# Overlapping the expert scatters: separate spare rows per tile in the plane buffer and one completion semaphore per output slot

A Trainium2 kernel in raw Bass, reviewed for correctness before it was run.

## The reference

~~~python
import numpy as np
import jax
import jax.numpy as jnp
def _softmax(x, axis=-1):
    return jax.nn.softmax(x, axis=axis)
def _gelu(x):
    return jax.nn.gelu(x, approximate=True)
def _silu(x):
    return jax.nn.silu(x)
def _sigmoid(x):
    return jax.nn.sigmoid(x)
def _layernorm(x, axis=-1, eps=1e-05):
    m = jnp.mean(x, axis=axis, keepdims=True)
    v = jnp.var(x, axis=axis, keepdims=True)
    return (x - m) / jnp.sqrt(v + eps)
def _scatter_add(tgt, idx, src, axis=0):
    return tgt.at[idx].add(src)
def _segment_sum(src, seg, n):
    return jax.ops.segment_sum(src, seg, n)
kernel_name = 'mk_seq_preln_d2_jaxref_r8_32ae03'
def setup_inputs(seed: int=0):
    np.random.seed(seed)
    _w = jnp.asarray
    def _L0_attn_setup():
        import jax, jax.numpy as jnp
        import numpy as np
        B, T, FEATS, HEAD = (2, 256, 256, 16)
        DIM_HEAD = FEATS // HEAD
        EPS = float(jnp.finfo(jnp.float32).eps)
        def _rms_norm(u, g):
            return u * jax.lax.rsqrt(jnp.mean(u * u, axis=-1, keepdims=True) + EPS) * g
        key = jax.random.key(seed)
        kx, kw = jax.random.split(key)
        x = jax.random.normal(kx, (B, T, FEATS), dtype=jnp.float32)
        W = jax.random.normal(kw, (FEATS, FEATS), dtype=jnp.float32) / np.sqrt(FEATS)
        g1 = jnp.ones((DIM_HEAD,), dtype=jnp.float32)
        g2 = jnp.ones((DIM_HEAD,), dtype=jnp.float32)
        g3 = jnp.ones((DIM_HEAD,), dtype=jnp.float32)
        return {'x': x, 'W': W, 'g1': g1, 'g2': g2, 'g3': g3}
    _L0_attn_in = _L0_attn_setup()
    def _L0_ffn_setup():
        import jax, jax.numpy as jnp
        import numpy as np
        B, S, D = (2, 512, 256)
        H = 512
        HS = H // 2
        E = 4
        TOPK = 2
        SCALE = 0.02
        def _swiglu(xt, wu, wg, wd):
            return jax.nn.silu(xt @ wu.T) * (xt @ wg.T) @ wd.T
        key = jax.random.key(seed)
        ks = jax.random.split(key, 8)
        return {'x': jax.random.normal(ks[0], (B, S, D), dtype=jnp.float32), 'gate_w': jax.random.normal(ks[1], (E, D), dtype=jnp.float32) * SCALE, 'w1': jax.random.normal(ks[2], (E, H, D), dtype=jnp.float32) * SCALE, 'w3': jax.random.normal(ks[3], (E, H, D), dtype=jnp.float32) * SCALE, 'w2': jax.random.normal(ks[4], (E, D, H), dtype=jnp.float32) * SCALE, 'sw1': jax.random.normal(ks[5], (HS, D), dtype=jnp.float32) * SCALE, 'sw3': jax.random.normal(ks[6], (HS, D), dtype=jnp.float32) * SCALE, 'sw2': jax.random.normal(ks[7], (D, HS), dtype=jnp.float32) * SCALE}
    _L0_ffn_in = _L0_ffn_setup()
    def _L1_attn_setup():
        import jax, jax.numpy as jnp
        import numpy as np
        B, T, D = (4, 512, 256)
        LAYER_ID, N_LAYERS = (0, 12)
        LN_EPS = 1e-05
        def _wkv(w, u, k, v):
            Bb, Tt, Dd = k.shape
            neg_ew = -jnp.exp(w)
            def step(carry, kv):
                aa, bb, pp = carry
                kt, vt = kv
                qt = jnp.maximum(pp, kt + u)
                e1 = jnp.exp(pp - qt)
                e2 = jnp.exp(kt + u - qt)
                out = (e1 * aa + e2 * vt) / (e1 * bb + e2)
                pp_new = jnp.maximum(pp + neg_ew, kt)
                f1 = jnp.exp(pp - pp_new)
                f2 = jnp.exp(kt - pp_new)
                return ((f1 * aa + f2 * vt, f1 * bb + f2, pp_new), out)
            init = (jnp.zeros((Bb, Dd), k.dtype), jnp.zeros((Bb, Dd), k.dtype), jnp.full((Bb, Dd), -1e+38, k.dtype))
            kT = jnp.swapaxes(k, 0, 1)
            vT = jnp.swapaxes(v, 0, 1)
            _, outT = jax.lax.scan(step, init, (kT, vT))
            return jnp.swapaxes(outT, 0, 1)
        key = jax.random.key(seed)
        ks = jax.random.split(key, 9)
        s = 0.02
        x = jax.random.normal(ks[0], (B, T, D), jnp.float32)
        Wk = jax.random.normal(ks[1], (D, D), jnp.float32) * s
        Wv = jax.random.normal(ks[2], (D, D), jnp.float32) * s
        Wr = jax.random.normal(ks[3], (D, D), jnp.float32) * s
        Wo = jax.random.normal(ks[4], (D, D), jnp.float32) * s
        tm_k = jax.random.uniform(ks[5], (1, 1, D), jnp.float32)
        tm_v = jax.random.uniform(ks[6], (1, 1, D), jnp.float32)
        tm_r = jax.random.uniform(ks[7], (1, 1, D), jnp.float32)
        ratio_0_to_1 = LAYER_ID / max(N_LAYERS - 1, 1)
        ratio_1_to_almost_0 = 1.0 - LAYER_ID / N_LAYERS
        i = jnp.arange(D, dtype=jnp.float32)
        time_decay = -5.0 + 8.0 * (i / (D - 1)) ** (0.7 + 1.3 * ratio_0_to_1)
        zigzag = (jnp.arange(D) % 3 - 1).astype(jnp.float32) * ratio_1_to_almost_0
        time_first = jnp.full((D,), jnp.log(jnp.float32(0.3))) + zigzag
        ln_g = jnp.ones((D,), jnp.float32)
        ln_b = jnp.zeros((D,), jnp.float32)
        return {'x': x, 'Wk': Wk, 'Wv': Wv, 'Wr': Wr, 'Wo': Wo, 'tm_k': tm_k, 'tm_v': tm_v, 'tm_r': tm_r, 'time_decay': time_decay, 'time_first': time_first, 'ln_g': ln_g, 'ln_b': ln_b}
    _L1_attn_in = _L1_attn_setup()
    def _L1_ffn_setup():
        import jax, jax.numpy as jnp
        import numpy as np
        NUM_EXPERTS = 8
        TOP_K = 2
        key = jax.random.key(seed)
        ks = jax.random.split(key, 7)
        B, S, H, I, E = (4, 256, 256, 256, NUM_EXPERTS)
        sc = 0.02
        return {'hidden_states': jax.random.normal(ks[0], (B, S, H), dtype=jnp.float32), 'gate_w': jax.random.normal(ks[1], (E, H), dtype=jnp.float32) * sc, 'gate_b': jax.random.normal(ks[2], (E,), dtype=jnp.float32) * sc, 'w1': jax.random.normal(ks[3], (E, 2 * I, H), dtype=jnp.float32) * sc, 'b1': jax.random.normal(ks[4], (E, 2 * I), dtype=jnp.float32) * sc, 'w2': jax.random.normal(ks[5], (E, H, I), dtype=jnp.float32) * sc, 'b2': jax.random.normal(ks[6], (E, H), dtype=jnp.float32) * sc}
    _L1_ffn_in = _L1_ffn_setup()
    _d = {'L0_attn_x': _L0_attn_in['x'], 'L0_attn_W': _L0_attn_in['W'], 'L0_attn_g1': _L0_attn_in['g1'], 'L0_attn_g2': _L0_attn_in['g2'], 'L0_attn_g3': _L0_attn_in['g3'], 'L0_ffn_gate_w': _L0_ffn_in['gate_w'], 'L0_ffn_w1': _L0_ffn_in['w1'], 'L0_ffn_w3': _L0_ffn_in['w3'], 'L0_ffn_w2': _L0_ffn_in['w2'], 'L0_ffn_sw1': _L0_ffn_in['sw1'], 'L0_ffn_sw3': _L0_ffn_in['sw3'], 'L0_ffn_sw2': _L0_ffn_in['sw2'], 'L1_attn_Wk': _L1_attn_in['Wk'], 'L1_attn_Wv': _L1_attn_in['Wv'], 'L1_attn_Wr': _L1_attn_in['Wr'], 'L1_attn_Wo': _L1_attn_in['Wo'], 'L1_attn_tm_k': _L1_attn_in['tm_k'], 'L1_attn_tm_v': _L1_attn_in['tm_v'], 'L1_attn_tm_r': _L1_attn_in['tm_r'], 'L1_attn_time_decay': _L1_attn_in['time_decay'], 'L1_attn_time_first': _L1_attn_in['time_first'], 'L1_attn_ln_g': _L1_attn_in['ln_g'], 'L1_attn_ln_b': _L1_attn_in['ln_b'], 'L1_ffn_gate_w': _L1_ffn_in['gate_w'], 'L1_ffn_gate_b': _L1_ffn_in['gate_b'], 'L1_ffn_w1': _L1_ffn_in['w1'], 'L1_ffn_b1': _L1_ffn_in['b1'], 'L1_ffn_w2': _L1_ffn_in['w2'], 'L1_ffn_b2': _L1_ffn_in['b2']}
    _x0 = _d['L0_attn_x']
    _d['L0_attn_x'] = jax.random.normal(jax.random.fold_in(jax.random.key(seed), 1), (8, 256, 256), dtype=_x0.dtype)
    del _x0
    return _d
def reference(L0_attn_x, L0_attn_W, L0_attn_g1, L0_attn_g2, L0_attn_g3, L0_ffn_gate_w, L0_ffn_w1, L0_ffn_w3, L0_ffn_w2, L0_ffn_sw1, L0_ffn_sw3, L0_ffn_sw2, L1_attn_Wk, L1_attn_Wv, L1_attn_Wr, L1_attn_Wo, L1_attn_tm_k, L1_attn_tm_v, L1_attn_tm_r, L1_attn_time_decay, L1_attn_time_first, L1_attn_ln_g, L1_attn_ln_b, L1_ffn_gate_w, L1_ffn_gate_b, L1_ffn_w1, L1_ffn_b1, L1_ffn_w2, L1_ffn_b2):
    def _L0_attn_ref(x, W, g1, g2, g3):
        import jax, jax.numpy as jnp
        import numpy as np
        B, T, FEATS, HEAD = (2, 256, 256, 16)
        DIM_HEAD = FEATS // HEAD
        EPS = float(jnp.finfo(jnp.float32).eps)
        def _rms_norm(u, g):
            return u * jax.lax.rsqrt(jnp.mean(u * u, axis=-1, keepdims=True) + EPS) * g
        Bb, Tt, C = x.shape
        sqrt_d = jnp.asarray(DIM_HEAD ** 0.5, dtype=x.dtype)
        w = (x @ W.T).reshape(Bb, Tt, HEAD, DIM_HEAD).transpose(0, 2, 1, 3)
        q = _rms_norm(w, g1)
        k = _rms_norm(w, g2)
        v = _rms_norm(w, g3)
        att = jnp.einsum('bhid,bhjd->bhij', q, k) / sqrt_d
        score = jax.nn.softmax(att, axis=-1) + jax.nn.softmax(att, axis=-2)
        y = jnp.einsum('bhij,bhjd->bihd', score, v).reshape(Bb, Tt, C)
        return y @ W
    def _L0_ffn_ref(x, gate_w, w1, w3, w2, sw1, sw3, sw2):
        import jax, jax.numpy as jnp
        import numpy as np
        B, S, D = (2, 512, 256)
        H = 512
        HS = H // 2
        E = 4
        TOPK = 2
        SCALE = 0.02
        def _swiglu(xt, wu, wg, wd):
            return jax.nn.silu(xt @ wu.T) * (xt @ wg.T) @ wd.T
        orig_shape = x.shape
        xt = x.reshape(-1, orig_shape[-1])
        T = xt.shape[0]
        logits = xt @ gate_w.T
        probs = jax.nn.softmax(logits, axis=-1)
        topk_weight, topk_idx = jax.lax.top_k(probs, TOPK)
        rows = jnp.arange(T)[:, None]
        combine = jnp.zeros((T, E), dtype=x.dtype).at[rows, topk_idx].add(topk_weight)
        y = jnp.zeros_like(xt)
        for e in range(E):
            y = y + combine[:, e:e + 1] * _swiglu(xt, w1[e], w3[e], w2[e])
        y = y + _swiglu(xt, sw1, sw3, sw2)
        return y.reshape(orig_shape)
    def _L1_attn_ref(x, Wk, Wv, Wr, Wo, tm_k, tm_v, tm_r, time_decay, time_first, ln_g, ln_b):
        import jax, jax.numpy as jnp
        import numpy as np
        B, T, D = (4, 512, 256)
        LAYER_ID, N_LAYERS = (0, 12)
        LN_EPS = 1e-05
        def _wkv(w, u, k, v):
            Bb, Tt, Dd = k.shape
            neg_ew = -jnp.exp(w)
            def step(carry, kv):
                aa, bb, pp = carry
                kt, vt = kv
                qt = jnp.maximum(pp, kt + u)
                e1 = jnp.exp(pp - qt)
                e2 = jnp.exp(kt + u - qt)
                out = (e1 * aa + e2 * vt) / (e1 * bb + e2)
                pp_new = jnp.maximum(pp + neg_ew, kt)
                f1 = jnp.exp(pp - pp_new)
                f2 = jnp.exp(kt - pp_new)
                return ((f1 * aa + f2 * vt, f1 * bb + f2, pp_new), out)
            init = (jnp.zeros((Bb, Dd), k.dtype), jnp.zeros((Bb, Dd), k.dtype), jnp.full((Bb, Dd), -1e+38, k.dtype))
            kT = jnp.swapaxes(k, 0, 1)
            vT = jnp.swapaxes(v, 0, 1)
            _, outT = jax.lax.scan(step, init, (kT, vT))
            return jnp.swapaxes(outT, 0, 1)
        xs = jnp.pad(x, ((0, 0), (1, 0), (0, 0)))[:, :-1, :]
        xk = x * tm_k + xs * (1.0 - tm_k)
        xv = x * tm_v + xs * (1.0 - tm_v)
        xr = x * tm_r + xs * (1.0 - tm_r)
        k = jnp.einsum('btd,ed->bte', xk, Wk)
        v = jnp.einsum('btd,ed->bte', xv, Wv)
        r = jax.nn.sigmoid(jnp.einsum('btd,ed->bte', xr, Wr))
        wkv = _wkv(time_decay, time_first, k, v)
        mu = jnp.mean(wkv, axis=-1, keepdims=True)
        var = jnp.mean(jnp.square(wkv - mu), axis=-1, keepdims=True)
        ln = (wkv - mu) * jax.lax.rsqrt(var + LN_EPS) * ln_g + ln_b
        rwkv = r * ln
        return jnp.einsum('btd,ed->bte', rwkv, Wo)
    def _L1_ffn_ref(hidden_states, gate_w, gate_b, w1, b1, w2, b2):
        import jax, jax.numpy as jnp
        import numpy as np
        NUM_EXPERTS = 8
        TOP_K = 2
        B, S, H = hidden_states.shape
        x = hidden_states.reshape(-1, H)
        logits = x @ gate_w.T + gate_b
        top_vals, top_idx = jax.lax.top_k(logits, TOP_K)
        routing = jax.nn.softmax(top_vals.astype(jnp.float32), axis=-1).astype(x.dtype)
        out = jnp.zeros_like(x)
        E = w1.shape[0]
        for e in range(E):
            h = x @ w1[e].T + b1[e]
            x_glu = h[:, 0::2]
            x_lin = h[:, 1::2]
            y = x_glu * jax.nn.sigmoid(1.702 * x_glu) * (x_lin + 1.0)
            ye = y @ w2[e].T + b2[e]
            we = jnp.sum(routing * (top_idx == e), axis=-1)
            out = out + ye * we[:, None]
        return out.reshape(B, S, H)
    x = L0_attn_x
    x = x + _L0_attn_ref(_layernorm(x, axis=-1), L0_attn_W, L0_attn_g1, L0_attn_g2, L0_attn_g3)
    x = x + _L0_ffn_ref(_layernorm(x, axis=-1), L0_ffn_gate_w, L0_ffn_w1, L0_ffn_w3, L0_ffn_w2, L0_ffn_sw1, L0_ffn_sw3, L0_ffn_sw2)
    x = x + _L1_attn_ref(_layernorm(x, axis=-1), L1_attn_Wk, L1_attn_Wv, L1_attn_Wr, L1_attn_Wo, L1_attn_tm_k, L1_attn_tm_v, L1_attn_tm_r, L1_attn_time_decay, L1_attn_time_first, L1_attn_ln_g, L1_attn_ln_b)
    x = x + _L1_ffn_ref(_layernorm(x, axis=-1), L1_ffn_gate_w, L1_ffn_gate_b, L1_ffn_w1, L1_ffn_b1, L1_ffn_w2, L1_ffn_b2)
    return x
_drawn_inputs = setup_inputs
def setup_inputs(seed=0):
    import zlib
    import numpy as np
    out = dict(_drawn_inputs(seed))
    spreads = {'L0_attn_g1': (1.0, 0.2),
     'L0_attn_g2': (1.0, 0.2),
     'L0_attn_g3': (1.0, 0.2),
     'L1_attn_ln_g': (1.0, 0.6),
     'L1_attn_ln_b': (0.0, 0.8)}
    factors = {'L0_ffn_gate_w': 8.0,
     'L0_ffn_w1': 8.0,
     'L0_ffn_w3': 8.0,
     'L0_ffn_w2': 8.0,
     'L0_ffn_sw1': 6.039,
     'L0_ffn_sw3': 5.949,
     'L0_ffn_sw2': 6.0,
     'L1_attn_Wk': 2.711,
     'L1_attn_Wr': 4.589,
     'L1_attn_tm_k': 8.0,
     'L1_attn_tm_v': 5.875,
     'L1_attn_tm_r': 8.0,
     'L1_attn_time_decay': 8.0,
     'L1_attn_time_first': 8.0,
     'L1_ffn_gate_w': 2.669,
     'L1_ffn_gate_b': 8.0,
     'L1_ffn_b1': 8.0,
     'L1_ffn_b2': 7.046}
    for name, (base, spread) in spreads.items():
        noise = np.random.default_rng([zlib.crc32(name.encode()), seed]).standard_normal(out[name].shape)
        drawn = base * np.exp(spread * noise) if base else spread * noise
        out[name] = jnp.asarray(drawn.astype(out[name].dtype))
    for name, factor in factors.items():
        out[name] = (out[name] * factor).astype(out[name].dtype)
    return out
~~~

## The kernel before

This version passed the check below.

Parts that the change does not touch are left out, as marked.

~~~python
from contextlib import ExitStack, contextmanager
import numpy as np
import concourse.bass as bass
from concourse import mybir
ALU = mybir.AluOpType
ACT = mybir.ActivationFunctionType
F32 = mybir.dt.float32
F32R = mybir.dt.float32r
AX_X = mybir.AxisListType.X
P = 128
B, T, D = 8, 256, 256
TOK = B * T
NT = TOK // P
KB = D // P
S = T // P
NH, DH = 16, 16
NP = NH // 2
LN_EPS = 1e-5
RMS_EPS = 1.1920928955078125e-07
def f32(ap):
    return ap.bitcast(F32)
def at_least(eng, semaphore, value):
# ... lines 23 to 38 left out
def shared_memory(nc, ctx):
    m = Names()
    sb = lambda name, shape, dt=F32: ctx.enter_context(nc.sbuf_tensor(name, shape, dt))
# ... lines 42 to 56 left out
    m.banks = ctx.enter_context(nc.psum_tensor("banks", [P, 8, 512], F32))
    return m
def setup_phase(nc, m, A, ctx):
    I32 = mybir.dt.int32
    ints = {n: ctx.enter_context(nc.sbuf_tensor(f"int_{n}", [P, w], I32)) for n, w in
            (("count_up", P), ("group_starts", NT), ("token", 2 * NT), ("neg_row", 1), ("f0", 4), ("f1", 8))}
    iota_done = nc.alloc_semaphore("iota_done")
    upper_ready = nc.alloc_semaphore("upper_ready")
    x_here, id_zero, id_ready, half_ready, bn_done, aggr_done, eps_done, rstd_done = (
        nc.alloc_semaphore(n) for n in
# ... lines 67 to 75 left out
    def _(pool):
# ... lines 77 to 83 left out
        pool.affine_select(out=m.upper[:], in_=m.ones[:], compare_op=ALU.is_ge, fill=0.0, base=-1,
                           pattern=[[1, P]], channel_multiplier=-1).then_inc(upper_ready, 1)
        pool.iota(ints["count_up"][:], [[1, P]], base=0, channel_multiplier=0).then_inc(iota_done, 1)
        pool.iota(ints["group_starts"][:], [[P, NT]], base=0, channel_multiplier=0).then_inc(iota_done, 1)
        pool.iota(ints["token"][:], [[0, 2], [P, NT]], base=-TOK, channel_multiplier=1).then_inc(iota_done, 1)
        pool.iota(ints["neg_row"][:], [[0, 1]], base=0, channel_multiplier=-1).then_inc(iota_done, 1)
        pool.iota(ints["f0"][:], [[1, 4]], base=-4, channel_multiplier=0).then_inc(iota_done, 1)
        pool.iota(ints["f1"][:], [[1, 8]], base=-8, channel_multiplier=0).then_inc(iota_done, 1)
# ... lines 92 to 95 left out
    def _(dve):
# ... lines 97 to 107 left out
        aggregate(dve, m, aggr_done)
        dve.tensor_scalar(m.var_eps[:], m.mv[:, :, 1], LN_EPS, None, ALU.add).then_inc(eps_done, 1)
def attention_phase(nc, m, A, ctx):
    SMALL_BOUND = 60.0
    NQ, QH = 4, 4
    NB = QH * S
    SUMS_ON_DVE = NB - S
    I32 = mybir.dt.int32
    sb = lambda name, shape, dt=F32: ctx.enter_context(nc.sbuf_tensor(f"a_{name}", shape, dt))
    sem = lambda name: nc.alloc_semaphore(f"a_{name}")
# ... lines 118 to 254 left out
    def _(sp):
        sp.dma_start(wt[:], A["L0_attn_WT"].rearrange("(k p) n -> p k n", p=P)).then_inc(loaded, 16)
        for g, name in ((g1, "L0_attn_g1"), (g2, "L0_attn_g2")):
            sp.dma_start(g[:], A[name].rearrange("(o d) -> o d", o=1).broadcast_to([P, DH])).then_inc(loaded, 16)
        sp.dma_start(g_cols[:], A["L0_attn_g_cols"]).then_inc(loaded, 16)
        sp.dma_start(w_stage[:], A["L0_attn_W"].rearrange("(k p) n -> p k n", p=P)).then_inc(loaded, 16)
# ... lines 261 to 367 left out
    def _(act):
        class Act(Work):
# ... lines 370 to 386 left out
            def exps(self, n):
# ... lines 388 to 390 left out
                def exp(j, summed):
                    i, s = j // S, j % S
                    return act.activation(
                        ebuf[:, n % 3, j, :], scores[:, i, s, :], ACT.Exp,
                        bias=neg_max[:, n % 2, j:j + 1] if self.maxima else 0.0,
                        accum_out=ssum[:, b % 2, NB * p + j:NB * p + j + 1] if summed else None)
                if self.maxima:
                    act.wait_ge(max_ready, n + 1)
# ... lines 399 to 425 left out
    def _(dve):
        class Dve(Work):
# ... lines 428 to 434 left out
            def root(self, b):
                dve.wait_ge(ms_in, b + 1)
                at_least(dve, rr_ready, b)
                dve.tensor_scalar(ms_eps[:], early[:, 0:S * NH], RMS_EPS, None, ALU.add).then_inc(ms_ready, 1)
            def scale_u(self, b):
                dve.wait_ge(rr_in, b + 1)
# ... lines 441 to 449 left out
            def exps(self, n):
                if self.maxima:
# ... lines 452 to 455 left out
                    dve.wait_ge(max_found, n + 1)
                    dve.tensor_scalar(neg_max[:, n % 2, :], row_max[:, n % 2, :], -1.0, None, ALU.mult).then_inc(max_ready, 1)
            def sums(self, n):
                b, p = n // NQ, n % NQ
# ... lines 460 to 462 left out
            def ratio(self, n):
# ... lines 464 to 473 left out
                r = rs[:, b % 2, here].rearrange("p (i s) -> p s i", s=S)
                dve.tensor_tensor(v2[:, :, :, 1, :], v1[:, :, :, 0, :], r.unsqueeze(3).broadcast_to([P, S, QH, DH]),
                                  ALU.mult).then_inc(vr_ready, 1)
            def collect(self, n):
# ... lines 478 to 482 left out
                r = rs[:, b % 2, NB * p:NB * p + NB].rearrange("p (i s) -> p s i", s=S)
                dve.tensor_tensor(ytmp[:], raw[:, :, :, 0, :], r.unsqueeze(3).broadcast_to([P, S, QH, DH]),
                                  ALU.mult).then_inc(ytmp_done, 1)
                dve.wait_ge(ytmp_done, n + 1)
# ... lines 487 to 505 left out
        then(dve.tensor_tensor(gq[:], g1[:], g2[:], ALU.mult))
        then(dve.tensor_scalar(gq[:], gq[:], float(DH) ** -0.5, None, ALU.mult))
        then(dve.tensor_scalar(neg_gq[:], gq[:], -1.0, None, ALU.mult))
        then(dve.tensor_tensor(abs_gq[:], gq[:], neg_gq[:], ALU.max))
        then(dve.tensor_reduce(most_gq[:], abs_gq[:], AX_X, ALU.max))
        then(dve.tensor_scalar(bound_large[:], most_gq[:], float(DH), SMALL_BOUND, ALU.mult, ALU.is_gt))
        dve.tensor_copy(is_large[:], bound_large[:]).then_inc(gq_ready, 1)
        then(dve.tensor_tensor(gq_col[:], g_cols[:, 0:1], g_cols[:, 1:2], ALU.mult))
        then(dve.tensor_scalar(gq_col[:], gq_col[:], float(DH) ** -0.5, None, ALU.mult))
        then(dve.tensor_scalar(odd_i[:], row_i[:], DH, None, ALU.bitwise_and))
        then(dve.tensor_copy(odd_f[:], odd_i[:]))
        then(dve.scalar_tensor_tensor(out=gq_of[:, 1:2], in0=odd_f[:], scalar=1.0 / DH, in1=gq_col[:],
                                      op0=ALU.mult, op1=ALU.mult))
        then(dve.tensor_tensor(gq_of[:, 0:1], gq_col[:], gq_of[:, 1:2], ALU.subtract))
        for k in range(KB):
            last = dve.tensor_scalar(w_g3[:, k, :], w_stage[:, k, :], g_cols[:, 2:3], None, ALU.mult)
        last.then_inc(w_ready, 1)
        dve.wait_ge(gaps_zero, 1)
        either(dve, Dve)
        dve.wait_ge(bn_done, B)
        aggregate(dve, m, aggr_done)
        dve.tensor_scalar(m.var_eps[:], m.mv[:, :, 1], LN_EPS, None, ALU.add).then_inc(eps_done, 1)
    @block.gpsimd
    def _(pool):
        class Pool(Work):
            def root(self, b):
# ... lines 532 to 534 left out
                at_least(pool, rr_in, b)
                pool.tensor_copy(rr_wide[:], rr[:].unsqueeze(2).broadcast_to([P, S * NH, DH])).then_inc(rr_ready, 1)
        pool.iota(row_i[:], [[0, 1]], base=0, channel_multiplier=1).then_inc(row_done, 1)
        pool.memset(sixteenth[:], 1.0 / DH).then_inc(row_done, 1)
# ... lines 539 to 549 left out
class Mixture:
    def __init__(self, tag, experts, hidden, gated, shared, slope, lin_bias):
        self.tag, self.experts, self.hidden, self.shared = tag, experts, hidden, shared
        self.gated = gated
        self.slope = slope
        self.lin_bias = lin_bias
        self.tiles = 2 * NT + experts - 1
        self.hb = hidden // P
def mixture_memory(nc, v, ctx):
    k = Names()
    sb = lambda name, shape, dt=F32: ctx.enter_context(nc.sbuf_tensor(f"{v.tag}_{name}", shape, dt))
    k.logits = sb("logits", [P, v.experts, NT])
    k.weight = sb("weight", [P, 2, NT])
    k.token_of = sb("token_of", [P, v.tiles], mybir.dt.uint32)
    k.slot_of = sb("slot_of", [P, v.tiles], mybir.dt.uint32)
    k.expert_of = sb("expert_of", [P, v.tiles], mybir.dt.int32)
    if v.lin_bias:
        k.b1, k.b2 = sb("b1", [P, v.experts, 2 * v.hidden]), sb("b2", [P, v.experts, D], F32R)
    k.xn_dram = nc.dram_tensor(f"{v.tag}_xn", [TOK + 1, D], F32).ap()
    k.y_dram = nc.dram_tensor(f"{v.tag}_y", [2 * TOK + P, D], F32).ap()
    return k
def mixture_weights(nc, v, k, ctx):
    sb = lambda name, shape: ctx.enter_context(nc.sbuf_tensor(f"{v.tag}_{name}", shape, F32R))
    k.w13 = [[sb(f"w13_{part}{kb}", [P, v.experts, 2 * v.hidden]) for kb in range(KB)] for part in ("hi", "lo")]
    k.w2 = [[sb(f"w2_{part}{hb}", [P, v.experts, D]) for hb in range(v.hb)] for part in ("hi", "lo")]
def router_phase(nc, m, A, v, k, ctx):
    E, HS = v.experts, 256
    HSB = HS // P
    sb = lambda name, shape, dt=F32: ctx.enter_context(nc.sbuf_tensor(f"{v.tag}r_{name}", shape, dt))
    sem = lambda name: nc.alloc_semaphore(f"{v.tag}r_{name}")
    xn = sb("xn", [P, 2, S, D])
    xt = sb("xt", [P, 2, KB, S * P])
    gate = sb("gate", [P, KB, E])
    gate_b = sb("gate_b", [P, E])
    w_shapes = ((KB, 2 * v.hidden), (v.hb, D))
    w_kinds = ((0,), (1,)) if 2 * E == B else ((0, 1), (0, 1))
    stages = {(kind, z): sb(f"stage{kind}{z}", [P, *w_shapes[kind]]) for z in range(2) for kind in w_kinds[z]}
    if v.shared:
# ... lines 588 to 591 left out
    (small_here, shared_here, xn_ready, stored0, stored1, xt_in_psum, xt_ready, lg_in_psum, lg_done, up_done,
     th_done, s1_done, h_done, down_done, added, bias_done) = (
        sem(n) for n in
        "small_here shared_here xn_ready stored0 stored1 xt_in_psum xt_ready lg_in_psum lg_done up_done "
        "th_done s1_done h_done down_done added bias_done".split())
    stage_here, w_hi_done, w_lo_done = ({key: sem(f"{n}{key[0]}{key[1]}") for key in stages}
                                        for n in ("stage_here", "w_hi_done", "w_lo_done"))
    stored = (stored0, stored1)
    if not v.shared:
        up_done = lg_in_psum
    bias_zero, spare_zero, spare_stored, b1_here = (sem(n) for n in ("bias_zero", "spare_zero", "spare_stored", "b1_here"))
    spare = sb("spare", [1, D])
    w_dram = (A["w13T"].rearrange("e (k p) n -> p e k n", p=P), A["w2T"].rearrange("e (k p) n -> p e k n", p=P))
    w_parts = (k.w13, k.w2)
    expert_at = lambda c, half: bass.ds(half if 2 * E == B else c, 1)
    C = B
# ... lines 608 to 639 left out
    def _(sp):
        sp.dma_start(gate[:], A["gateT"].rearrange("(k p) n -> p k n", p=P)).then_inc(small_here, 16)
        if v.lin_bias:
            sp.dma_start(gate_b[:], A["gate_b"].rearrange("(o d) -> o d", o=1).broadcast_to([P, E])).then_inc(small_here, 16)
            sp.dma_start(bias_stage2[:], A["b2"].rearrange("(o e) n -> o e n", o=1).broadcast_to([2, E, D])).then_inc(small_here, 16)
        if v.shared:
            sp.dma_start(s13[:], A["s13T"].rearrange("(k p) n -> p k n", p=P)).then_inc(shared_here, 16)
            sp.dma_start(s2[:], A["s2T"].rearrange("(k p) n -> p k n", p=P)).then_inc(shared_here, 16)
        class Sp(Work):
            def norm(self, c, z, half):
                sp.wait_ge(xn_ready, c + 1)
                sp.dma_start(k.xn_dram[0:TOK].rearrange("(c s p) d -> c p s d", s=S, p=P)[bass.ds(c, 1)].rearrange("c p s d -> p (c s) d"),
                             xn[:, z]).then_inc(stored[z], 16)
            def weights(self, c, z, half, first=False):
# ... lines 654 to 662 left out
        if v.lin_bias:
            sp.dma_start(k.b1[:], A["b1"].rearrange("(o e) n -> o e n", o=1).broadcast_to([P, E, 2 * v.hidden])).then_inc(b1_here, 16)
            sp.wait_ge(b1_here, 16)
        for z in range(2):
            sp.wait_ge(stored[z], 16 * C // 2)
        sp.wait_ge(spare_zero, 1)
        sp.dma_start(k.xn_dram[TOK:TOK + 1], spare[:]).then_inc(spare_stored, 16)
        sp.wait_ge(spare_stored, 16)
    @block.gpsimd
# ... lines 672 to 737 left out
    def _(dve):
        class Dve(Work):
# ... lines 740 to 748 left out
            def products(self, c, z):
# ... lines 750 to 752 left out
                if v.lin_bias:
                    ins = dve.tensor_tensor(out, lg, gate_b[:].unsqueeze(2).broadcast_to([P, E, S]), ALU.add)
                else:
                    ins = dve.tensor_copy(out, lg)
# ... lines 757 to 778 left out
        if v.lin_bias:
# ... lines 780 to 782 left out
            dve.wait_ge(bias_done, 1)
            dve.scalar_tensor_tensor(out=flat(k.b2), in0=f32(flat(k.b2)), scalar=m.neg_row[0:2, 0:1], in1=flat(bias_stage2),
                                     op0=ALU.mult, op1=ALU.add).then_inc(bias_done, 1)
        schedule(dve, Dve())
def rank_phase(nc, m, v, k, ctx):
    E, NTL = v.experts, v.tiles
    I32, F16 = mybir.dt.int32, mybir.dt.float16
    sb = lambda name, shape, dt=F32: ctx.enter_context(nc.sbuf_tensor(f"{v.tag}k_{name}", shape, dt))
    sem = lambda name: nc.alloc_semaphore(f"{v.tag}k_{name}")
    lg = k.logits
    mx, oh, eq, imin = sb("mx", [P, 2, NT]), sb("oh", [P, 2, E, NT]), sb("eq", [P, E, NT]), sb("imin", [P, NT])
    lg2, both, ex, diff, ex2 = (sb("lg2", [P, E, NT]), sb("both", [P, E, NT]), sb("ex", [P, E, NT]),
                                sb("diff", [P, NT]), sb("ex2", [P, NT]))
    total = sb("total", [P, NT])
    count, before, zeros = sb("count", [P, E, NT]), sb("before", [P, E, NT]), sb("zeros", [P, E * NT])
    upto_here = sb("upto_here", [P, E, NT])
    ne, full, group_end, base = sb("ne", [P, E]), sb("full", [P, E, NT]), sb("group_end", [P, E]), sb("base", [P, E])
    groups_of = sb("groups_of", [P, E])
    rank, picked, posf = sb("rank", [P, E, NT]), sb("picked", [P, E, NT]), sb("posf", [P, 2, NT])
    tile_i, row_i = sb("tile_i", [P, 2 * NT], I32), sb("row_i", [P, 2 * NT], I32)
    tile_f, row_f = sb("tile_f", [P, 2 * NT]), sb("row_f", [P, 2 * NT])
    tile_oh, tile_tok = sb("tile_oh", [P, 2 * NT, NTL]), sb("tile_tok", [P, 2 * NT, 2, NTL], F16)
    pos_i, unused = sb("pos_i", [P, 2, NT], I32), sb("unused", [P, NTL])
    row_oh = sb("row_oh", [P, 2 * NT, P], F16)
    passed, ef = sb("passed", [P, NTL, E]), sb("ef", [P, NTL])
    step, scalar_step, picks, ranked, rows_ready, listed, zeros_ready, tiles_known, first_plane = (
        sem(n) for n in "step scalar_step picks ranked rows_ready listed zeros_ready tiles_known first_plane".split())
    e_last = lambda ap: ap.rearrange("p e t -> p t e")
    over_e = lambda ap: ap.unsqueeze(1).broadcast_to([P, E, NT])
    over_t = lambda ap: ap.unsqueeze(2).broadcast_to([P, E, NT])
    block = ctx.enter_context(nc.Block())
    @block.gpsimd
    def _(pool):
        pool.memset(zeros[:], 0.0).then_inc(zeros_ready, 1)
    @block.scalar
    def _(act):
        act.wait_ge(picks, 1)
        act.activation(ex[:], eq[:], ACT.Exp).then_inc(scalar_step, 1)
        act.activation(ex2[:], diff[:], ACT.Exp).then_inc(scalar_step, 1)
        act.wait_ge(tiles_known, 1)
        act.activation(tile_tok[:, 0:NT, 1, :], tile_oh[:, 0:NT, :], ACT.Copy, scale=-1.0).then_inc(first_plane, 1)
    @block.tensor
    def _(pe):
# ... lines 826 to 828 left out
        pe.matmul(m.banks[:, 1, 0:E * NT], m.ones[:], flat, start=True, stop=True).then_inc(listed, 1)
        pe.wait_ge(rows_ready, 1)
        for j in range(2 * NT):
            last = pe.matmul(m.banks[:, 2, 0:NTL], row_oh[:, j, :], tile_tok[:, j, 0, :],
                             start=(j == 0), stop=(j == 2 * NT - 1))
        last.then_inc(listed, 1)
        pe.wait_ge(first_plane, 1)
        for j in range(NT):
            last = pe.matmul(m.banks[:, 3, 0:NTL], row_oh[:, j, :], tile_tok[:, j, 1, :],
                             start=(j == 0), stop=(j == NT - 1))
        last.then_inc(listed, 1)
    @block.vector
    def _(dve):
        done = [0]
        def then(ins):
            done[0] += 1
            ins.then_inc(step, 1)
            dve.wait_ge(step, done[0])
        source = lg
        for c in range(2):
            then(dve.tensor_reduce(mx[:, c, :], e_last(source[:]), AX_X, ALU.max))
            then(dve.tensor_tensor(eq[:], source[:], over_e(mx[:, c, :]), ALU.is_equal))
            then(dve.tensor_tensor(eq[:], eq[:], over_t(m.expert_less[v.tag][:]), ALU.mult))
            then(dve.tensor_reduce(imin[:], e_last(eq[:]), AX_X, ALU.min))
            then(dve.tensor_tensor(oh[:, c], eq[:], over_e(imin[:]), ALU.is_equal))
            if c == 0:
                then(dve.scalar_tensor_tensor(out=lg2[:].rearrange("p e t -> p (e t)"),
                                              in0=oh[:, 0].rearrange("p e t -> p (e t)"), scalar=-3e38,
                                              in1=lg[:].rearrange("p e t -> p (e t)"), op0=ALU.mult, op1=ALU.add))
                source = lg2
        then(dve.tensor_tensor(both[:], oh[:, 0], oh[:, 1], ALU.add))
        dve.tensor_tensor(diff[:], mx[:, 1, :], mx[:, 0, :], ALU.subtract).then_inc(ranked, 1)
        dve.wait_ge(ranked, 1)
        dve.tensor_tensor(eq[:], lg[:], over_e(mx[:, 0, :]), ALU.subtract).then_inc(picks, 1)
        dve.wait_ge(scalar_step, 2)
        if v.gated == "all":
            then(dve.tensor_reduce(total[:], e_last(ex[:]), AX_X, ALU.add))
        else:
            then(dve.tensor_scalar(total[:], ex2[:], 1.0, None, ALU.add))
        then(dve.reciprocal(k.weight[:, 0, :], total[:]))
        then(dve.tensor_tensor(k.weight[:, 1, :], ex2[:], k.weight[:, 0, :], ALU.mult))
# ... lines 870 to 879 left out
        then(dve.tensor_tensor(base[:], group_end[:], groups_of[:], ALU.subtract))
        then(dve.scalar_tensor_tensor(out=base[:], in0=base[:], scalar=float(P), in1=before[:, :, 0],
                                      op0=ALU.mult, op1=ALU.subtract))
        then(dve.tensor_tensor(flat(rank), m.banks[:, 0, 0:E * NT], flat(before), ALU.add))
# ... lines 884 to 888 left out
        pos = pos_i[:].rearrange("p c t -> p (c t)")
        dve.tensor_scalar(tile_i[:], pos, 7, None, ALU.arith_shift_right)
        then(dve.tensor_scalar(row_i[:], pos, P - 1, None, ALU.bitwise_and))
        dve.tensor_copy(tile_f[:], tile_i[:])
        then(dve.tensor_copy(row_f[:], row_i[:]))
        wide = lambda ap, n: ap.unsqueeze(2).broadcast_to([P, 2 * NT, n])
        dve.tensor_tensor(tile_oh[:], wide(tile_f[:], NTL),
                          m.count_up[:, 0:NTL].unsqueeze(1).broadcast_to([P, 2 * NT, NTL]), ALU.is_equal).then_inc(tiles_known, 1)
        dve.tensor_tensor(row_oh[:], wide(row_f[:], P), m.count_up[:].unsqueeze(1).broadcast_to([P, 2 * NT, P]), ALU.is_equal)
        dve.wait_ge(tiles_known, 1)
        dve.tensor_tensor(tile_tok[:, :, 0, :], tile_oh[:], wide(m.token[:], NTL), ALU.mult).then_inc(rows_ready, 1)
        then(dve.tensor_tensor(passed[:], group_end[:].unsqueeze(1).broadcast_to([P, NTL, E]),
                               m.count_up[:, 0:NTL].unsqueeze(2).broadcast_to([P, NTL, E]), ALU.is_le))
        then(dve.tensor_reduce(ef[:], passed[:], AX_X, ALU.add))
        then(dve.tensor_scalar(ef[:], ef[:], float(E - 1), None, ALU.min))
        then(dve.tensor_copy(k.expert_of[:], ef[:]))
        dve.wait_ge(listed, 2)
        token, plane = m.banks[:, 2, 0:NTL], m.banks[:, 3, 0:NTL]
        then(dve.tensor_scalar(k.token_of[:], token, float(TOK), None, ALU.add))
        then(dve.scalar_tensor_tensor(out=unused[:], in0=token, scalar=0.0, in1=m.neg_row[:].broadcast_to([P, NTL]),
                                      op0=ALU.is_equal, op1=ALU.mult))
        dve.wait_ge(listed, 3)
        then(dve.scalar_tensor_tensor(out=unused[:], in0=plane, scalar=float(TOK), in1=unused[:],
                                      op0=ALU.mult, op1=ALU.subtract))
        then(dve.scalar_tensor_tensor(out=k.slot_of[:], in0=unused[:], scalar=2.0 * TOK, in1=token,
                                      op0=ALU.add, op1=ALU.add))
def expert_phase(nc, m, v, k, ctx, A, r):
    HB, NTL, HID = v.hb, v.tiles, v.hidden
    GB, YB, SCATTER_LAG = 6, 4, 3
    sb = lambda name, shape, dt=F32: ctx.enter_context(nc.sbuf_tensor(f"{v.tag}x_{name}", shape, dt))
    sem = lambda name: nc.alloc_semaphore(f"{v.tag}x_{name}")
    xg = sb("xg", [P, GB, D])
    xt_hi, xt_lo = sb("xt_hi", [P, 2, KB * P], F32R), sb("xt_lo", [P, 2, KB * P], F32R)
    th, s1, h = (sb(n, [P, 2, HID]) for n in ("th", "s1", "h"))
    if v.lin_bias:
        hb1 = sb("hb1", [P, 2, 2 * HID])
    ht_hi, ht_lo = sb("ht_hi", [P, 2, HID], F32R), sb("ht_lo", [P, 2, HID], F32R)
    yout = sb("yout", [P, YB, D])
    (xt_in_psum, xth, xtl, up_done, hb1_done, th_done, s1_done, h_done, ht_in_psum, hth, htl, down_done, y_done) = (
        sem(n) for n in
        "xt_in_psum xth xtl up_done hb1_done th_done s1_done h_done ht_in_psum hth htl down_done y_done".split())
    up_read = hb1_done if v.lin_bias else h_done
    gathered = [sem(f"gathered{z}") for z in range(GB)]
    scattered = sem("scattered")
    r_loaded, decay_grown, sign_done, r_edges = (sem(n) for n in "r_loaded decay_grown sign_done r_edges".split())
    PREPARE_FROM = 4
    U = 2 * HID // 512
    up_banks = lambda t: m.banks[:, U * (t % 2):U * (t % 2) + U, :].rearrange("p b n -> p (b n)")
    glu = lambda t: up_banks(t)[:, 0:HID]
    lin = lambda t: up_banks(t)[:, HID:2 * HID]
    x_turned = lambda t: m.banks[:, 4 + t % 2, 0:D]
    h_turned = m.banks[:, 6, 0:HID]
    y_psum = m.banks[:, 7, 0:D]
    def schedule(w):
        w.turn_x(0)
        w.turn_x(1)
        w.pick(0)
        w.up(0)
        w.pick(1)
        w.turn_x(2)
        for t in range(NTL):
            if t + 1 < NTL:
                w.up(t + 1)
            if t + 2 < NTL:
                w.pick(t + 2)
            w.turn_h(t)
            if t + 3 < NTL:
                w.turn_x(t + 3)
            if t > 0:
                w.down(t - 1)
        w.down(NTL - 1)
    block = ctx.enter_context(nc.Block())
    @block.gpsimd
    def _(pool):
        def gather(t):
            at_least(pool, xt_in_psum, t - GB + 1)
            pool.indirect_dma_start(xg[:, t % GB, :], None, k.xn_dram,
                                    bass.IndirectOffsetOnAxis(ap=k.token_of[:, t:t + 1], axis=0)).then_inc(gathered[t % GB], 16)
        for t in range(GB):
            gather(t)
        if r:
            pool.memset(r.cen_other[:], -1.0 / D)
            pool.memset(r.mean_of[:], 1.0 / D).then_inc(r_edges, 1)
            pool.wait_ge(r_edges, 1)
            pool.tensor_tensor(r.cen_same[:], m.ident[:], r.mean_of[:], ALU.subtract)
        for t in range(NTL + SCATTER_LAG):
            if t + GB < NTL:
                gather(t + GB)
            if t >= SCATTER_LAG:
                done = t - SCATTER_LAG
                pool.wait_ge(y_done, done + 1)
                at_least(pool, scattered, 16 * done)
                pool.indirect_dma_start(k.y_dram, bass.IndirectOffsetOnAxis(ap=k.slot_of[:, done:done + 1], axis=0),
                                        yout[:, done % YB, :], None).then_inc(scattered, 16)
        pool.wait_ge(scattered, 16 * NTL)
    if r:
        @block.sync
        def _(sp):
            column = lambda name: A[name].rearrange("(k p) -> p k", p=P)
            for i, n in enumerate("kvr"):
                sp.dma_start(r.tm[:, i, :], column(f"tm_{n}"), allow_slow_non_contiguous=True).then_inc(r_loaded, 16)
            for t, n in ((r.decay, "time_decay"), (r.first, "time_first"), (r.gain, "ln_g"), (r.shift, "ln_b")):
                sp.dma_start(t[:], column(n), allow_slow_non_contiguous=True).then_inc(r_loaded, 16)
            for i, n in enumerate("kvro"):
                sp.dma_start(r.w_stage[:, i], A[f"W{n}T"].rearrange("(k p) n -> p k n", p=P)).then_inc(r_loaded, 16)
            sp.wait_ge(r_loaded, 16 * 11)
    @block.tensor
    def _(pe):
        class PE:
            expert = {}
            def turn_x(self, t):
                pe.wait_ge(gathered[t % GB], 16 * (t // GB + 1))
                at_least(pe, xtl, t - 1)
# ... lines 1002 to 1040 left out
    def _(act):
        class Act:
# ... lines 1043 to 1048 left out
                at_least(act, s1_done, t - 1)
                if v.lin_bias:
                    act.wait_ge(hb1_done, t + 1)
                    act.activation(th[:, t % 2, :], hb1[:, t % 2, 0:HID], ACT.Tanh, scale=v.slope / 2).then_inc(th_done, 1)
                else:
                    act.wait_ge(up_done, t + 1)
                    act.activation(th[:, t % 2, :], glu(t), ACT.Tanh, scale=v.slope / 2).then_inc(th_done, 1)
            def up(self, t):
                if t == 0 or not v.lin_bias:
                    self.tanh(t)
            def turn_h(self, t):
                act.wait_ge(ht_in_psum, t + 1)
                at_least(act, down_done, t - 1)
                act.activation(ht_hi[:, t % 2, :], h_turned, ACT.Copy, scale=0.5).then_inc(hth, 1)
                if v.lin_bias and t + 1 < NTL:
                    self.tanh(t + 1)
            def down(self, t):
                act.wait_ge(down_done, t + 1)
                at_least(act, scattered, 16 * (t - YB + 1))
                act.activation(yout[:, t % YB, :], y_psum, ACT.Copy).then_inc(y_done, 1)
                if r and t == PREPARE_FROM - 1:
                    act.wait_ge(r_loaded, 16 * 11)
                    act.activation(r.grown[:], r.decay[:], ACT.Exp).then_inc(decay_grown, 1)
        act.preload_act_table(ACT.Tanh)
        schedule(Act())
    @block.vector
    def _(dve):
        class Dve:
            def pick(self, t): pass
            def turn_x(self, t):
                dve.wait_ge(xth, t + 1)
                at_least(dve, up_done, t - 1)
                dve.tensor_tensor(xt_lo[:, t % 2, :], x_turned(t), f32(xt_hi[:, t % 2, :]), ALU.subtract).then_inc(xtl, 1)
            def gated(self, t):
                glu_part, lin_part = (hb1[:, t % 2, 0:HID], hb1[:, t % 2, HID:2 * HID]) if v.lin_bias else (glu(t), lin(t))
                dve.wait_ge(th_done, t + 1)
                at_least(dve, h_done, t - 1)
# ... lines 1086 to 1088 left out
                at_least(dve, ht_in_psum, t - 1)
                dve.scalar_tensor_tensor(out=h[:, t % 2, :], in0=lin_part, scalar=float(v.lin_bias), in1=s1[:, t % 2, :],
                                         op0=ALU.add, op1=ALU.mult).then_inc(h_done, 1)
            def up(self, t):
# ... lines 1093 to 1102 left out
            def turn_h(self, t):
                dve.wait_ge(hth, t + 1)
                at_least(dve, down_done, t - 1)
                dve.scalar_tensor_tensor(out=ht_lo[:, t % 2, :], in0=h_turned, scalar=0.5, in1=f32(ht_hi[:, t % 2, :]),
                                         op0=ALU.mult, op1=ALU.subtract).then_inc(htl, 1)
                if v.lin_bias and t + 1 < NTL:
                    self.gated(t + 1)
            def down(self, t):
                if r:
                    self.prepare(t - PREPARE_FROM)
            def prepare(self, n):
                if n == 0:
                    dve.wait_ge(r_loaded, 16 * 11)
                    dve.wait_ge(decay_grown, 1)
                    dve.tensor_scalar(r.tm_less[:], r.tm[:], -1.0, 1.0, ALU.mult, ALU.add).then_inc(sign_done, 1)
                    dve.tensor_scalar(r.gain[:], r.gain[:], 0.5, None, ALU.mult).then_inc(sign_done, 1)
                    dve.tensor_scalar(r.shift[:], r.shift[:], 0.5, None, ALU.mult).then_inc(sign_done, 1)
                    dve.tensor_scalar(r.grown[:], r.grown[:], -1.0, None, ALU.mult)
                elif 1 <= n <= 3 * KB:
                    kind, kb = (n - 1) // KB, (n - 1) % KB
                    dve.wait_ge(sign_done, 3)
                    dve.tensor_scalar(r.w_mixed[:, kind, 0, kb, :], r.w_stage[:, kind, kb, :], r.tm[:, kind, kb:kb + 1], None,
                                      ALU.mult)
                    dve.tensor_scalar(r.w_mixed[:, kind, 1, kb, :], r.w_stage[:, kind, kb, :], r.tm_less[:, kind, kb:kb + 1], None,
                                      ALU.mult)
                elif 3 * KB < n <= 4 * KB:
                    eb = n - 1 - 3 * KB
                    dve.tensor_scalar(r.wo_gain[:, eb, :], r.w_stage[:, 3, eb, :], r.gain[:, eb:eb + 1], None, ALU.mult)
                    dve.tensor_scalar(r.wo_shift[:, eb, :], r.w_stage[:, 3, eb, :], r.shift[:, eb:eb + 1], None, ALU.mult)
        schedule(Dve())
def planes_phase(nc, m, v, k, out, ctx):
    sb = lambda name, shape, dt=F32: ctx.enter_context(nc.sbuf_tensor(f"{v.tag}c_{name}", shape, dt))
    sem = lambda name: nc.alloc_semaphore(f"{v.tag}c_{name}")
    y = sb("y", [P, 2, NT, D])
    here = [[sem(f"here{c}{b}") for b in range(B)] for c in range(2)]
    first_added, added, stored = (sem(n) for n in "first_added added stored".split())
    rows = lambda dram, b: dram[S * P * b:S * P * (b + 1)].rearrange("(s p) d -> p s d", p=P)
    block = ctx.enter_context(nc.Block())
    @block.scalar
    def _(act):
        for b in range(B):
            act.dma_start(y[:, 1, S * b:S * b + S, :], rows(k.y_dram[TOK:2 * TOK], b)).then_inc(here[1][b], 16)
    @block.vector
    def _(dve):
# ... lines 1147 to 1157 left out
    def _(sp):
        for b in range(B):
            sp.dma_start(y[:, 0, S * b:S * b + S, :], rows(k.y_dram[0:TOK], b)).then_inc(here[0][b], 16)
        for b in range(B):
            sp.wait_ge(added, b + 1)
            sp.dma_start(rows(out, b), m.x_res[:, S * b:S * b + S, :]).then_inc(stored, 16)
        sp.wait_ge(stored, 16 * B)
def rwkv_memory(nc, ctx):
    EB = KB
    r = Names()
    sb = lambda name, shape, dt=F32: ctx.enter_context(nc.sbuf_tensor("r_" + name, shape, dt))
# ... lines 1169 to 1175 left out
def rwkv_phase(nc, m, r, k, ctx):
    EB = KB
    NEVER = -1e38
    sb = lambda name, shape, dt=F32: ctx.enter_context(nc.sbuf_tensor("r_" + name, shape, dt))
    sem = lambda name: nc.alloc_semaphore("r_" + name)
# ... lines 1181 to 1191 left out
    names = ("edges first_weighed second_weighed first_added added stats_done mv_done ve_in_done root_done neg_mean_ready "
# ... lines 1193 to 1195 left out
             "out_done x_done bn_done aggr_done eps_done next_rstd")
    done = {n: sem(n) for n in names.split()}
    here = [[sem(f"here{c}{b}") for b in range(B)] for c in range(2)]
    flat = lambda t: t.rearrange("p e t -> p (e t)")
    top, k_in = kt[:, 1], kt[:, 0, :, 0:T]
# ... lines 1201 to 1284 left out
    def _(sp):
        for b in range(B):
            for c in range(2):
                plane = k.y_dram[c * TOK + S * P * b:c * TOK + S * P * (b + 1)]
                sp.dma_start(y[:, c, S * b:S * b + S, :], plane.rearrange("(s p) d -> p s d", p=P)).then_inc(here[c][b], 16)
    @block.tensor
# ... lines 1291 to 1405 left out
    def _(dve):
        class Dve(Work):
            def stats(self, b):
# ... lines 1409 to 1417 left out
                dve.wait_ge(done["mv_done"], b + 1)
                dve.tensor_scalar(less_mean[:, two], m.mv[:, two, 0], -1.0, None, ALU.mult)
                dve.tensor_scalar(ve_in[:, two], m.mv[:, two, 1], LN_EPS, None, ALU.add).then_inc(done["ve_in_done"], 1)
            def scores(self, b):
                dve.wait_ge(done["k_ready"], b + 1)
                for eb in range(EB):
                    last = dve.tensor_tensor_scan(top[:, eb, 1:T + 1], r.grown[:, eb:eb + 1].broadcast_to([P, T]), k_in[:, eb, :], NEVER, ALU.add, ALU.max)
                last.then_inc(done["top_done"], 1)
                dve.wait_ge(done["top_done"], b + 1)
# ... lines 1427 to 1463 left out
            def vary(self, b):
                dve.wait_ge(done["var_done"], b + 1)
                at_least(dve, done["rstd_done"], b)
                dve.tensor_scalar(ve[:], bank(5)[:, 0:S], LN_EPS, None, ALU.add).then_inc(done["ve_done"], 1)
            def add(self, b):
                dve.wait_ge(done["out_done"], b + 1)
# ... lines 1470 to 1482 left out
        aggregate(dve, m, done["aggr_done"])
        dve.tensor_scalar(m.var_eps[:], m.mv[:, :, 1], LN_EPS, None, ALU.add).then_inc(done["eps_done"], 1)
    @block.gpsimd
    def _(pool):
# ... lines 1487 to 1539 left out
def phase(nc):
# ... lines 1541 to 1544 left out
    nc.all_engine_barrier()
def mixture_layer(nc, m, A, v, all_inputs, r, out=None):
    with ExitStack() as layer:
        k = mixture_memory(nc, v, layer)
# ... lines 1549 to 1561 left out
def laid_out(inputs):
# ... lines 1563 to 1565 left out
    a = {
# ... lines 1567 to 1569 left out
        "L0_attn_g_cols": np.stack([np.tile(i[f"L0_attn_g{n}"], P // DH) for n in (1, 2, 3)], axis=1),
# ... lines 1571 to 1584 left out
def kernel(**inputs):
# ... lines 1586 to 1589 left out
    A = {name[3:]: nc.dram_tensor(name, a.shape, mybir.dt.from_np(a.dtype), kind="ExternalInput").ap()
         for name, a in arrays.items()}
    out = nc.dram_tensor("out_x", (TOK, D), F32, kind="ExternalOutput").ap()
# ... lines 1593 to 1596 left out
~~~

## The change

The expert phase scatters each 128-row output tile into `k.y_dram`, and until now each scatter waited for the previous one to land. The change gives every tile its own 128 spare rows for padding slots, so that no two scatters name the same row. The single `scattered` semaphore becomes one per `yout` slot. Up to four scatters can then be in flight, and ScalarE waits only for the one that last used the slot it is about to overwrite.

~~~diff
--- before.py
+++ after.py
@@ -565,9 +565,9 @@
     k.expert_of = sb("expert_of", [P, v.tiles], mybir.dt.int32)
     if v.lin_bias:
         k.b1, k.b2 = sb("b1", [P, v.experts, 2 * v.hidden]), sb("b2", [P, v.experts, D], F32R)
     k.xn_dram = nc.dram_tensor(f"{v.tag}_xn", [TOK + 1, D], F32).ap()
-    k.y_dram = nc.dram_tensor(f"{v.tag}_y", [2 * TOK + P, D], F32).ap()
+    k.y_dram = nc.dram_tensor(f"{v.tag}_y", [2 * TOK + v.tiles * P, D], F32).ap()
     return k
 def mixture_weights(nc, v, k, ctx):
     sb = lambda name, shape: ctx.enter_context(nc.sbuf_tensor(f"{v.tag}_{name}", shape, F32R))
     k.w13 = [[sb(f"w13_{part}{kb}", [P, v.experts, 2 * v.hidden]) for kb in range(KB)] for part in ("hi", "lo")]
@@ -802,8 +802,9 @@
     tile_i, row_i = sb("tile_i", [P, 2 * NT], I32), sb("row_i", [P, 2 * NT], I32)
     tile_f, row_f = sb("tile_f", [P, 2 * NT]), sb("row_f", [P, 2 * NT])
     tile_oh, tile_tok = sb("tile_oh", [P, 2 * NT, NTL]), sb("tile_tok", [P, 2 * NT, 2, NTL], F16)
     pos_i, unused = sb("pos_i", [P, 2, NT], I32), sb("unused", [P, NTL])
+    neg_spare = sb("neg_spare", [P, NTL])
     row_oh = sb("row_oh", [P, 2 * NT, P], F16)
     passed, ef = sb("passed", [P, NTL, E]), sb("ef", [P, NTL])
     step, scalar_step, picks, ranked, rows_ready, listed, zeros_ready, tiles_known, first_plane = (
         sem(n) for n in "step scalar_step picks ranked rows_ready listed zeros_ready tiles_known first_plane".split())
@@ -843,8 +844,9 @@
         def then(ins):
             done[0] += 1
             ins.then_inc(step, 1)
             dve.wait_ge(step, done[0])
+        dve.tensor_scalar(neg_spare[:], m.count_up[:, 0:NTL], -float(P), m.neg_row[:, 0:1], ALU.mult, ALU.add)
         source = lg
         for c in range(2):
             then(dve.tensor_reduce(mx[:, c, :], e_last(source[:]), AX_X, ALU.max))
             then(dve.tensor_tensor(eq[:], source[:], over_e(mx[:, c, :]), ALU.is_equal))
@@ -904,9 +906,9 @@
         then(dve.tensor_copy(k.expert_of[:], ef[:]))
         dve.wait_ge(listed, 2)
         token, plane = m.banks[:, 2, 0:NTL], m.banks[:, 3, 0:NTL]
         then(dve.tensor_scalar(k.token_of[:], token, float(TOK), None, ALU.add))
-        then(dve.scalar_tensor_tensor(out=unused[:], in0=token, scalar=0.0, in1=m.neg_row[:].broadcast_to([P, NTL]),
+        then(dve.scalar_tensor_tensor(out=unused[:], in0=token, scalar=0.0, in1=neg_spare[:],
                                       op0=ALU.is_equal, op1=ALU.mult))
         dve.wait_ge(listed, 3)
         then(dve.scalar_tensor_tensor(out=unused[:], in0=plane, scalar=float(TOK), in1=unused[:],
                                       op0=ALU.mult, op1=ALU.subtract))
@@ -928,9 +930,9 @@
         sem(n) for n in
         "xt_in_psum xth xtl up_done hb1_done th_done s1_done h_done ht_in_psum hth htl down_done y_done".split())
     up_read = hb1_done if v.lin_bias else h_done
     gathered = [sem(f"gathered{z}") for z in range(GB)]
-    scattered = sem("scattered")
+    scattered = [sem(f"scattered{z}") for z in range(YB)]
     r_loaded, decay_grown, sign_done, r_edges = (sem(n) for n in "r_loaded decay_grown sign_done r_edges".split())
     PREPARE_FROM = 4
     U = 2 * HID // 512
     up_banks = lambda t: m.banks[:, U * (t % 2):U * (t % 2) + U, :].rearrange("p b n -> p (b n)")
@@ -976,12 +978,12 @@
                 gather(t + GB)
             if t >= SCATTER_LAG:
                 done = t - SCATTER_LAG
                 pool.wait_ge(y_done, done + 1)
-                at_least(pool, scattered, 16 * done)
                 pool.indirect_dma_start(k.y_dram, bass.IndirectOffsetOnAxis(ap=k.slot_of[:, done:done + 1], axis=0),
-                                        yout[:, done % YB, :], None).then_inc(scattered, 16)
-        pool.wait_ge(scattered, 16 * NTL)
+                                        yout[:, done % YB, :], None).then_inc(scattered[done % YB], 16)
+        for z in range(YB):
+            pool.wait_ge(scattered[z], 16 * ((NTL - z + YB - 1) // YB))
     if r:
         @block.sync
         def _(sp):
             column = lambda name: A[name].rearrange("(k p) -> p k", p=P)
@@ -1063,9 +1065,9 @@
                 if v.lin_bias and t + 1 < NTL:
                     self.tanh(t + 1)
             def down(self, t):
                 act.wait_ge(down_done, t + 1)
-                at_least(act, scattered, 16 * (t - YB + 1))
+                at_least(act, scattered[t % YB], 16 * (t // YB))
                 act.activation(yout[:, t % YB, :], y_psum, ACT.Copy).then_inc(y_done, 1)
                 if r and t == PREPARE_FROM - 1:
                     act.wait_ge(r_loaded, 16 * 11)
                     act.activation(r.grown[:], r.decay[:], ACT.Exp).then_inc(decay_grown, 1)
~~~

## The check

The check is the build for the chip, then a run in the instruction-level simulator with its race detector on. The run must end, and the outputs must be finite and agree with the reference within bounds. The ways it can end:

A. it passes
B. a data race: two accesses to the same memory (SBUF, PSUM or DRAM) that nothing orders, a PSUM bank conflict among them
C. a semaphore race: a wait that different increments can meet, or an increment or clear that is not ordered with a wait and can change what the wait sees
D. deadlock or hang: instructions wait on each other for ever, whether the build finds the cycle, the simulator stops, or the run times out
E. NaN or inf turns up in an output or on the way
F. wrong values: finite, but they differ from the reference by more than the check allows
G. a read of memory that was never written or still holds another tile's data, or an access out of bounds
H. the build refuses the kernel: no space, an operand or instruction that the hardware rules do not allow, or a check of the builder such as low-precision accumulation
I. the chip stops the program with an error

## The review, before the run

**Do concurrent scatters write the same row?** This is the main risk, because `at_least(pool, scattered, 16 * done)` was the only order between scatters fewer than four tiles apart.
- Real tokens: `token` is in -2048..-1. The first choice has `plane` = -1, giving slot `token + TOK`; the second has `plane` = 0, giving `token + 2*TOK`. Every (token, choice) pair has its own row below 4096.
- Padding: `token` = 0 and `plane` = 0. `neg_spare` is `count_up * -128 + neg_row`, that is -(128t + p). The `subtract` makes it +(128t + p), so the slot is 4096 + 128t + p, different for every (t, p).
- Under the old formula padding row p was shared by all tiles, and overlapping would have been a real write-write race. The new formula removes it.
- The largest row is 4096 + 128·NTL - 1, and the tensor has `2 * TOK + v.tiles * P` rows, so access stays in bounds. Values up to 9087 are exact in fp32.

**`yout` reuse.** ScalarE writes slot t%4 after `at_least(act, scattered[t % YB], 16 * (t // YB))`. Exactly t//4 earlier tiles used that slot. For t = 4 the wait is 16 (tile 0); for t = 9 it is 32 (tiles 1 and 5). VectorE and TensorE do not touch `yout`.

**Semaphore ambiguity.** The Trainium skill's DMA page warns that two in-flight DMAs sharing a semaphore can satisfy a wait early. Here scatter t+4 needs `y_done` ≥ t+5. ScalarE gives that only after its wait for the full count of scatter t on the same semaphore. Each semaphore therefore has at most one DMA in flight.

**Final waits.** `(NTL - z + YB - 1) // YB` gives 9, 9, 9, 8 for NTL = 35 (sum 35) and 10, 10, 10, 9 for NTL = 39 (sum 39). Every scatter has landed before the block ends, and later phases read only rows below `2 * TOK`.

**Deadlock.** GpSimd loses a wait and gains none inside the loop. ScalarE at tile t needs scatter t-4, as before. GpSimd issues it in iteration t-1, after at most a gather that needs `xt_in_psum` ≥ t. `turn_x(t - 1)` is scheduled well ahead of `down(t)`.

**`neg_spare` ordering.** It is written on VectorE without an increment and read on VectorE much later. Many `then(...)` calls intervene, and each waits for a later VectorE instruction. The passing version relied on the same cover for `tile_i`, which carries no increment and is read after `then` on `row_i`. The inputs `count_up` and `neg_row` are constants from the setup phase, already read on VectorE in this kernel.

**Operands.** `in1=neg_spare[:]` is [P, NTL], matching `token` and `unused`. Only `in0` is in PSUM. The `tensor_scalar` mixes an immediate with a [P, 1] pointer; both are fp32. For used slots the product is ±0 and harmless.

**Space.** `neg_spare` costs at most 156 bytes per partition. Three more semaphores per expert phase matter only if the kernel is near the semaphore limit without recycling; the lines of `phase` that would settle this are left out. Names carry the tag and index, so they do not collide.

**Numerics.** Row values and arithmetic are the same; only padding destinations move, and nobody reads them.

**Least trusted place.** It is the pair of unordered indirect writes to `k.y_dram`. They are disjoint by row, but a detector that took an indirect destination as the whole tensor would report a race. The router already lets two stores to `k.xn_dram` at `bass.ds(c, 1)` be outstanding on `stored[0]` and `stored[1]`. If `c` is a register there, that points to run-time addresses being compared, under which these scatters are clean.

Chances: A 74, B 15, C 3, D 1, E 0, F 2, G 1, H 3, I 1.

Forecast: A

## The result

The version passed the check. It also gave the right result on a Trainium2 chip.

## An earlier try

An earlier version of this change failed with a semaphore race:

~~~text
SemaphoreRace: Activation (I-9945) waits for semaphore $119 f0x_scattered >= 16, which can be met by Pool (I-6367) (incremented it to 16) and also by Pool (I-6391) (incremented it to 64): on hardware the wait may pass after either.
~~~

From that version to this one:

~~~diff
--- before.py
+++ after.py
@@ -925,19 +925,19 @@
     if v.lin_bias:
         hb1 = sb("hb1", [P, 2, 2 * HID])
     ht_hi, ht_lo = sb("ht_hi", [P, 2, HID], F32R), sb("ht_lo", [P, 2, HID], F32R)
     yout = sb("yout", [P, YB, D])
     (xt_in_psum, xth, xtl, up_done, hb1_done, th_done, s1_done, h_done, ht_in_psum, hth, htl, down_done, y_done) = (
         sem(n) for n in
         "xt_in_psum xth xtl up_done hb1_done th_done s1_done h_done ht_in_psum hth htl down_done y_done".split())
     up_read = hb1_done if v.lin_bias else h_done
     gathered = [sem(f"gathered{z}") for z in range(GB)]
-    scattered = sem("scattered")
+    scattered = [sem(f"scattered{z}") for z in range(YB)]
     r_loaded, decay_grown, sign_done, r_edges = (sem(n) for n in "r_loaded decay_grown sign_done r_edges".split())
     PREPARE_FROM = 4
     U = 2 * HID // 512
     up_banks = lambda t: m.banks[:, U * (t % 2):U * (t % 2) + U, :].rearrange("p b n -> p (b n)")
     glu = lambda t: up_banks(t)[:, 0:HID]
     lin = lambda t: up_banks(t)[:, HID:2 * HID]
     x_turned = lambda t: m.banks[:, 4 + t % 2, 0:D]
     h_turned = m.banks[:, 6, 0:HID]
     y_psum = m.banks[:, 7, 0:D]
@@ -974,20 +974,21 @@
             pool.wait_ge(r_edges, 1)
             pool.tensor_tensor(r.cen_same[:], m.ident[:], r.mean_of[:], ALU.subtract)
         for t in range(NTL + SCATTER_LAG):
             if t + GB < NTL:
                 gather(t + GB)
             if t >= SCATTER_LAG:
                 done = t - SCATTER_LAG
                 pool.wait_ge(y_done, done + 1)
                 pool.indirect_dma_start(k.y_dram, bass.IndirectOffsetOnAxis(ap=k.slot_of[:, done:done + 1], axis=0),
-                                        yout[:, done % YB, :], None).then_inc(scattered, 16)
-        pool.wait_ge(scattered, 16 * NTL)
+                                        yout[:, done % YB, :], None).then_inc(scattered[done % YB], 16)
+        for z in range(YB):
+            pool.wait_ge(scattered[z], 16 * ((NTL - z + YB - 1) // YB))
     if r:
         @block.sync
         def _(sp):
             column = lambda name: A[name].rearrange("(k p) -> p k", p=P)
             for i, n in enumerate("kvr"):
                 sp.dma_start(r.tm[:, i, :], column(f"tm_{n}"), allow_slow_non_contiguous=True).then_inc(r_loaded, 16)
             for t, n in ((r.decay, "time_decay"), (r.first, "time_first"), (r.gain, "ln_g"), (r.shift, "ln_b")):
                 sp.dma_start(t[:], column(n), allow_slow_non_contiguous=True).then_inc(r_loaded, 16)
             for i, n in enumerate("kvro"):
@@ -1059,19 +1060,19 @@
                     self.tanh(t)
             def turn_h(self, t):
                 act.wait_ge(ht_in_psum, t + 1)
                 at_least(act, down_done, t - 1)
                 act.activation(ht_hi[:, t % 2, :], h_turned, ACT.Copy, scale=0.5).then_inc(hth, 1)
                 if v.lin_bias and t + 1 < NTL:
                     self.tanh(t + 1)
             def down(self, t):
                 act.wait_ge(down_done, t + 1)
-                at_least(act, scattered, 16 * (t - YB + 1))
+                at_least(act, scattered[t % YB], 16 * (t // YB))
                 act.activation(yout[:, t % YB, :], y_psum, ACT.Copy).then_inc(y_done, 1)
                 if r and t == PREPARE_FROM - 1:
                     act.wait_ge(r_loaded, 16 * 11)
                     act.activation(r.grown[:], r.decay[:], ACT.Exp).then_inc(decay_grown, 1)
         act.preload_act_table(ACT.Tanh)
         schedule(Act())
     @block.vector
     def _(dve):
         class Dve:
~~~

## Why

**Semaphore counts.** The earlier try decides this place. It already had the spare rows and had already dropped `at_least(pool, scattered, 16 * done)`, but it kept one semaphore. The tool refused a wait for `f0x_scattered >= 16` that one Pool increment "(incremented it to 16)" and another "(incremented it to 64)" could both meet.

In that code ScalarE waited for `16 * (t - YB + 1)`, which equals 16 only at t = 4. The first four scatters wait for `y_done` of 1 to 4, and the gathers issued before them for `xt_in_psum` of at most 7, which `schedule` places before `down(4)`; so none of them depends on that wait. All four could be in flight when ScalarE waited, and 16 did not say that slot 0 was free.

Now `scattered[t % YB]` counts one slot. Slot 0 is used by tiles 0, 4, 8 and so on. ScalarE reaches `.then_inc(y_done, 1)` of tile 4 only after `at_least(act, scattered[t % YB], 16 * (t // YB))` has seen 16 from tile 0. GpSimd issues scatter 4 only after `pool.wait_ge(y_done, done + 1)`. Scatters on one semaphore are therefore chained, and each multiple of 16 has one meaning.

**The wait's value.** For tile t, exactly t // 4 earlier tiles used the slot. A target of `16 * (t // YB + 1)` would include tile t itself. In code order, ScalarE's wait stands before its `y_done` increment, and GpSimd's wait for that increment stands before scatter t, so neither side could move (not run).

**Final waits.** With 35 tiles the four targets count 9, 9, 9, 8 scatters; with 39 they count 10, 10, 10, 9. These equal the increments each semaphore receives. A count one too high would never be met; one too low would leave a scatter out of the wait (neither was run).

**Rows of `k.y_dram`.** A padding slot has `token` 0 and `plane` 0. `neg_spare` holds -(128t + p), and the `subtract` turns it into +(128t + p). The final step adds `2.0 * TOK`, so the row is 4096 + 128t + p, unique to its tile and partition. Real rows lie below 4096, one per token and choice.

The largest row is 9087 for 39 tiles, and the tensor then has 4096 + 39·128 = 9088 rows. With the old `m.neg_row` source, row 4096 + p could be named by several tiles, and nothing would order scatters fewer than four tiles apart any more (not run in that form). Keeping the old `2 * TOK + P` rows would have sent later tiles' padding out of bounds (not run).

**`neg_spare`.** It is written first on VectorE and read many instructions later, after many `then(...)` waits on later VectorE work. A write placed directly before its reader, without `then`, would lose that cover (not run).

**What is not settled.** The pass does not show whether the race detector compares indirect scatters row by row or leaves such pairs alone. Output values cannot settle it either, because the printed readers of `k.y_dram` stop at row `2 * TOK`. No time is shown, so the gain is unknown.

## On a chip

The version also gave the right result on a Trainium2 chip. A chip run sees only the timings that occurred, and the Trainium skill's DMA page says that the up to 16 engines behind one DMA finish independently; that the result holds under other timings rests on the per-slot waits in the code. A collision between spare rows would not show in the output at all, so their separation rests on the code's arithmetic.

## The review in hindsight

The forecast was right. The deciding step was "Each semaphore therefore has at most one DMA in flight", reached by following tile t + 4 from its `y_done` back to ScalarE's wait on the same semaphore. The earlier try failed for lack of exactly that chain: with one semaphore, four scatters could count into it together.

The row arithmetic and the final counts were worked with real numbers and hold. The 15 given to B rested on how the detector treats indirect destinations. The review's hint from `k.xn_dram` was marked as conditional, and the pass alone does not confirm it.

## What to carry to other kernels

When a wait that kept DMAs one at a time is removed, list every later wait on their semaphore and ask which DMAs can be in flight there. If more than one can count into it and a wait there asks for less than their total, give each buffer slot its own semaphore and show that the next DMA on a slot cannot start before the previous one's full count was awaited. Check also what else the removed wait ordered, such as destination rows that several DMAs shared. Recount the closing waits for each semaphore when the number of trips is not a multiple of the number of slots.
